# A change to a kernel

A Trainium2 kernel in raw Bass. Each change is traced through the code before it is run; then its result is given, and at the end why.

## The inputs

From the reference program:

~~~python
kernel_name = 'mk_lm_tower_d1_tok_ids256_r4_24edc1'
~~~

The reference program's inputs, by name, type and shape:

~~~text
x: int32 [64, 128]
fside_BS_t: float32 [64, 128]
L0_tok_weight: float32 [64, 256]
L0_attn_Wq: float32 [64, 512]
L0_attn_Wk: float32 [64, 512]
L0_attn_Wv: float32 [64, 512]
L0_attn_Wo: float32 [512, 64]
L0_ffn_router_w1: float32 [64, 32]
L0_ffn_router_b1: float32 [32]
L0_ffn_router_w2: float32 [32, 6]
L0_ffn_router_b2: float32 [6]
L0_ffn_expert_w1: float32 [6, 64, 64]
L0_ffn_expert_b1: float32 [6, 64]
L0_ffn_expert_w2: float32 [6, 64, 64]
L0_ffn_expert_b2: float32 [6, 64]
L0_ffn_expert_w3: float32 [6, 64, 64]
L0_ffn_expert_b3: float32 [6, 64]
~~~

## The kernel

This version passes the check below. Parts that the changes do not touch are left out, as marked.

~~~python
from contextlib import ExitStack
import concourse.bass as bass
from concourse import mybir
F32 = mybir.dt.float32
F32R = mybir.dt.float32r
BF16 = mybir.dt.bfloat16
I32 = mybir.dt.int32
ALU = mybir.AluOpType
ACT = mybir.ActivationFunctionType
AX = mybir.AxisListType
P = 128
D = 64
HEADS = 8
NV = 256
VK = NV // P
NB = 64
S = 128
E = 6
PAIRS = E // 2
EPS = 1e-5
SCALE = float(D) ** 0.5
CG = 8
NG = NV // CG
FB = 16
NF = D // FB
UG = 8
UNITS = NF * NG // UG
UPF = NG // UG
GS_RING, G2_RING, BD_RING = 3, 4, 3
UH = UG // 2
NC = 16
BH = NB // 2
BEHIND = 5
FIRST = 16
PARTS = ((0, 0, NB), (1, 0, NB), (2, 0, FIRST), (2, FIRST, NB))
HEAD_ORDER = (0, 2, 4, 6, 1, 3, 5, 7)
T_BANKS = (2, 3, 4, 0)
BANK_ORDER = (0, 2, 1, 3)
QT = 4
TB = 8
STEPS = NB // TB
TOK = TB * S
HT = TOK // 2
RT = 15
LAG = 1
Z = 3
GROWS = 2 * Z * Z * E
RING = 4
H_RING = 6
C_ID, C_IOTA, C_MASK, C_SEL, C_BM, C_TIE, C_CA, C_CB, C_END = (
    0, 128, 130, 138, 156, 161, 197, 197 + NC, 197 + 2 * NC)
A_BITS, B_BITS = 0x33, 0xCC
def home(r, m):
    return 4 * (m // 2) + 2 * r + m % 2
def build(nc, x_flat, x_t, consts, tab, wk, wqt, wvt, wo, rw1, rb1, rw2, rb2,
          w1, b1, w2, b2, w3, b3, out):
    vo_dram = nc.dram_tensor("vo_scratch", (NV, HEADS, D), F32, kind="Internal").ap()
    parts_dram = nc.dram_tensor("parts_scratch", (RING, Z * E, TOK), BF16, kind="Internal").ap()
    gate_dram = nc.dram_tensor("gate_scratch", (RING, E, TOK), F32, kind="Internal").ap()
    ids_dram = nc.dram_tensor("ids_scratch", (1, NB * S), BF16, kind="Internal").ap()
    with ExitStack() as ctx:
        def sem(name):
            return ctx.enter_context(nc.semaphore(name))
        def sb(name, shape, dt=F32, where=ctx):
            return where.enter_context(nc.sbuf_tensor(name, shape, dt))
        PS = ctx.enter_context(nc.psum_tensor("PS", [P, 8, 512], F32))
        cst = sb("cst", [P, C_END])
        ident = cst[:, C_ID:C_ID + P]
# ... lines 69 to 79 left out
        W3s = sb("W3s", [P, PAIRS, D])
        BB = sb("BB", [GROWS, 2, D], BF16)
# ... lines 82 to 84 left out
        A = sb("A", [P, NG // 2, NV], F32, att)
        VOr = sb("VOr", [P, NG // 2, D], F32, att)
        BD = [sb(f"BD{i}", [P, UH, QT, FB], F32, att) for i in range(BD_RING)]
# ... lines 88 to 109 left out
        WVO = sb("WVO", [P, HEADS, D], F32, setup)
        VOs = sb("VOs", [P, VK, HEADS * D], F32, setup)
        kT = sb("kT", [P, 4, NV], F32, setup)
        TS = sb("TS", [P, NG, CG, HEADS], F32, setup)
# ... lines 114 to 118 left out
        OH = [sb(f"OH{i}", [P, VK, TOK], BF16) for i in range(2)]
        rem_s = [sb(f"rem_s{i}", [P, VK, TB, FB]) for i in range(2)]
        H2 = [sb(f"H2{i}", [P, TB, D]) for i in range(H_RING)]
        xc = sb("xc", [P, TB, D])
        sq = sb("sq", [P, TB, D + 1])
        nrm = sb("nrm", [P, TB // 2, 2, D])
        st = sb("st", [P, 4, TB])
        X2 = [sb(f"X2{i}", [P, HT]) for i in range(RING)]
        RH = sb("RH", [P, TOK // 4])
        lg = sb("lg", [P, TB, E])
        lead, beats = sb("lead", [P, TB, E, E]), sb("beats", [P, TB, E, E])
        rank = sb("rank", [P, TB, E])
        ex, second, g1, both = (sb(n, [P, TB, E]) for n in ("ex", "second", "g1", "both"))
        gate = sb("gate", [P, D])
        rt = sb("rt", [P, 8, TB])
        GT = [sb(f"GT{i}", [TB * E, P]) for i in range(2)]
        WB = [sb(f"WB{i}", [P, PAIRS, TOK]) for i in range(RING)]
        GR = sb("GR", [TB * E, P])
        GZ = [sb(f"GZ{i}", [TB * E, Z, P], BF16) for i in range(2)]
        GP = [sb(f"GP{i}", [GROWS, HT], BF16) for i in range(RING)]
        H1 = [sb(f"H1{q}", [P, TOK]) for q in range(PAIRS)]
        H2g = [sb(f"H2g{q}", [P, TOK]) for q in range(PAIRS)]
        OT = sb("OT", [P, HT])
        Y = [sb(f"Y{i}", [P, TB, D]) for i in range(2)]
        ld_tab, ld_c, ld_x, ld_k, ld_q, ld_v, ld_o = (sem(n) for n in (
            "ld_tab", "ld_c", "ld_x", "ld_k", "ld_q", "ld_v", "ld_o"))
        ld_r, ld_w1, ld_b, ld_w2, ld_w3 = (sem(n) for n in ("ld_r", "ld_w1", "ld_b", "ld_w2", "ld_w3"))
        ln0, ln0_pool, const_ready, nT_ps, nT_sb, x_bits = (sem(n) for n in (
            "ln0", "ln0_pool", "const_ready", "nT_ps", "nT_sb", "x_bits"))
        ld_ids, ids_ok, ids_st = sem("ld_ids"), sem("ids_ok"), sem("ids_st")
        k_ps, k_act, k_dve, t_ps, t_act, t_dve = (sem(n) for n in ("k_ps", "k_act", "k_dve", "t_ps", "t_act", "t_dve"))
        wvo_ps, wvo_act, wvo_dve, vo_ps, vo_sb = (sem(n) for n in ("wvo_ps", "wvo_act", "wvo_dve", "vo_ps", "vo_sb"))
        vo_st, vo_ld = [sem(f"vo_st{k}") for k in range(VK)], [sem(f"vo_ld{k}") for k in range(VK)]
        oh_ready, cnt_ps, cnt_sb, cnt_ld = sem("oh_ready"), sem("cnt_ps"), sem("cnt_sb"), sem("cnt_ld")
        lg_ps, a_ready = sem("lg_ps"), sem("a_ready")
        bias_ps, sel_dve, bias_dve = sem("bias_ps"), sem("sel_dve"), sem("bias_dve")
        bd_ready, g_ps, gs_act, gs_dve = (sem(n) for n in ("bd_ready", "g_ps", "gs_act", "gs_dve"))
        sent = [[sem(f"sent{i}{j}") for j in range(4)] for i in range(GS_RING)]
        o_ps, o_sb, ot_ps, h_tab = (sem(n) for n in ("o_ps", "o_sb", "ot_ps", "h_tab"))
        x_ld = [sem(f"x_ld{i}") for i in range(2)]
        oh_b, h_ps, h_sb = sem("oh_b"), sem("h_ps"), sem("h_sb")
        rem_ok, mid_ok, lo_ok = (sem(n) for n in ("rem_ok", "mid_ok", "lo_ok"))
        cut_dve, cut_act, cut_pool = (sem(n) for n in ("cut_dve", "cut_act", "cut_pool"))
        ln_dve, ln_act, ln_pool = sem("ln_dve"), sem("ln_act"), sem("ln_pool")
        x_ps, x_sb, rh_ps, rh_sb = (sem(n) for n in ("x_ps", "x_sb", "rh_ps", "rh_sb"))
        nrm_half, turn_half = sem("nrm_half"), sem("turn_half")
        rl_ps, rt_dve, ex_act, gate_ready, gt_ps, gt_sb = (sem(n) for n in (
            "rl_ps", "rt_dve", "ex_act", "gate_ready", "gt_ps", "gt_sb"))
        gate_st = [sem(f"gate_st{i}") for i in range(2)]
        wb_ld = [[sem(f"wb_ld{i}{q}") for q in range(PAIRS)] for i in range(RING)]
        gp_ld = [sem(f"gp_ld{i}") for i in range(RING)]
        parts_ok, parts_st = sem("parts_ok"), [sem(f"parts_st{i}") for i in range(2)]
        lower_done = sem("lower_done")
        over_ps, over_sb = sem("over_ps"), sem("over_sb")
        l1_ps, h1_sb, l2_ps, h2_sb, l3_ps, ot_sb, y_ps, y_sb = (sem(n) for n in (
            "l1_ps", "h1_sb", "l2_ps", "h2_sb", "l3_ps", "ot_sb", "y_ps", "y_sb"))
        y_st = [sem(f"y_st{i}") for i in range(2)]
        B_G, B_LG, B_O, B_OT = 0, 4, 4, 6
        B_H, B_X, B_L1, B_L2, B_Y = 0, 1, 3, 5, 7
        C_RL = TOK // 4
        def x_load(eng, i):
            eng.dma_start(xb[i % 2][:], ids_dram[:, i * TOK:(i + 1) * TOK].broadcast_to([P, TOK]))\
               .then_inc(x_ld[i % 2], 16)
        def send_unit(eng, n):
            half = n // 2
            if half == 2 and n % 2 == 0:
                eng.wait_ge(lg_ps, UPF)
            if half == 3 and n % 2 == 0:
                eng.wait_ge(cnt_ps, 1)
            if half >= G2_RING and n % 2 == 0:
                if half % 2 == 0:
                    eng.wait_ge(lower_done, (half - G2_RING) // 2 + 1)
                else:
                    eng.wait_ge(o_ps, 4 * ((half - G2_RING) // 2 + 1))
            for m in BANK_ORDER:
                eng.wait_ge(gs_dve if m >= 2 else gs_act, 2 * n + m % 2 + 1)
                first = home(n % 2, m)
                eng.dma_start(G2[half % G2_RING][first::8, :, :],
                              Gs[n % GS_RING][:, m, :]).then_inc(sent[n % GS_RING][m], 16)
        def bank_sent(eng, n, m):
            eng.wait_ge(sent[n % GS_RING][m], 16 * (n // GS_RING + 1))
        def wb_count(s, q):
            return 32 * (s // RING + 1 - (s % RING == 0 and q == 0))
        def part_of(tab, i):
            return tab[:, :, i * TB:(i + 1) * TB, :].rearrange("p k b f -> p k (b f)")
        def upper(ap):
            return ap.bitcast(BF16).rearrange("p k b (f two) -> p k b f two", two=2)[:, :, :, :, 1]
        def last_of(ap, i):
            return ap[:, :, i * TB:(i + 1) * TB, (NF - 1) * FB:]
        def l2_bank(s, q):
            return B_L1 if (s, q) == (STEPS - 1, PAIRS - 1) else B_L2
        def two_banks(b):
            return PS[:, b:b + 2, :].rearrange("p b n -> p (b n)")
        def place(n):
            return (4 * ((n - BEHIND) // 4), (n - BEHIND) % 4) if n >= BEHIND else (0, -1)
        def part_of_table(ap, p, k):
            q, b0, b1 = PARTS[p]
            return ap[:, k, b0:b1, q * FB:(q + 1) * FB]
        def o_bank(m):
            return B_O + m % 2 if m < 4 * NF - 2 else B_G + m % 2
        def over(ap, n):
            return ap.unsqueeze(2).broadcast_to([ap.shape[0], ap.shape[1], n])
        def head_pair(ap, b):
            h = HEAD_ORDER[2 * b]
            return ap[:, :, :, h:h + 3:2].rearrange("p g c h -> p h g c")
        block = ctx.enter_context(nc.Block())
        @block.sync
        def _(sp):
            sp.dma_start(table[:], tab.rearrange("(k p) d -> p k d", p=P)).then_inc(ld_tab, 16)
            sp.dma_start(cst[:], consts).then_inc(ld_c, 16)
            sp.dma_start(wk_s[:], wk.rearrange("p (q m) -> p q m", m=P)).then_inc(ld_k, 16)
            sp.dma_start(wqt_s[:], wqt.rearrange("(q p) d -> p q d", p=P)).then_inc(ld_q, 16)
            sp.dma_start(R1[:], rw1).then_inc(ld_r, 16)
# ... lines 232 to 235 left out
            sp.dma_start(ids_dram.rearrange("o (b s) -> (o b) s", s=S), ids_b[:]).then_inc(ids_st, 16)
            sp.dma_start(W3s[:], w3.rearrange("(q p) o -> p q o", p=P)).then_inc(ld_w3, 16)
            for k in range(VK):
                sp.wait_ge(vo_sb, k + 1)
# ... lines 240 to 256 left out
            x_load(sp, 3)
            def result_out(s):
                sp.wait_ge(y_sb, s + 1)
                sp.dma_start(out[s * TB:(s + 1) * TB].rearrange("t p f -> p t f"), Y[s % 2][:]).then_inc(y_st[s % 2], 16)
            for i in range(STEPS + LAG):
                if i + 4 < STEPS:
                    sp.wait_ge(oh_b, VK * (i + 3))
                    x_load(sp, i + 4)
                if i >= 3:
                    result_out(i - 3)
                if i < STEPS:
                    sp.wait_ge(gt_sb, i + 1)
                    if i >= RING:
                        for q in range(PAIRS):
                            if wb_count(i - RING, q):
                                sp.wait_ge(wb_ld[i % RING][q], wb_count(i - RING, q))
                    sp.dma_start(gate_dram[i % RING].rearrange("e (t k) -> (e t) k", k=S),
                                 GT[i % 2][:]).then_inc(gate_st[i % 2], 16)
                    sp.wait_ge(parts_ok, 4 * (i + 1))
                    if i >= RING:
                        sp.wait_ge(gp_ld[i % RING], 32 * (i // RING))
                    sp.dma_start(parts_dram[i % RING].rearrange("(z e) (t k) -> (e t) z k", z=Z, k=S),
                                 GZ[i % 2][:]).then_inc(parts_st[i % 2], 16)
                    sp.wait_ge(gate_st[i % 2], 16 * (i // 2 + 1))
                    if i >= RING:
                        sp.wait_ge(h2_sb, PAIRS * (i - RING + 1))
                    for q in range(i == 0, PAIRS):
                        for e in range(2):
                            src = gate_dram[i % RING][2 * q + e:2 * q + e + 1].broadcast_to([D, TOK])
                            sp.dma_start(WB[i % RING][e * D:(e + 1) * D, q, :], src).then_inc(wb_ld[i % RING][q], 16)
                    sp.wait_ge(parts_st[i % 2], 16 * (i // 2 + 1))
                    if i >= RING:
                        sp.wait_ge(l3_ps, PAIRS * (i - RING + 1))
                    for u in range(2):
                        src = parts_dram[i % RING][:, u * HT:(u + 1) * HT]
                        sp.dma_start(GP[i % RING][u * Z * Z * E:(u + 1) * Z * Z * E, :],
                                     src.unsqueeze(0).broadcast_to([Z, Z * E, HT])).then_inc(gp_ld[i % RING], 16)
            for s in range(STEPS - 2, STEPS):
                result_out(s)
            for i in range(2):
                sp.wait_ge(y_st[i], 16 * (STEPS // 2))
        @block.gpsimd
        def _(pool):
            pool.memset(mhalf[:], -0.5).then_inc(const_ready, 1)
            pool.memset(sq0[:, :, D:], EPS).then_inc(const_ready, 1)
            pool.wait_ge(ln0, 4)
            pool.wait_ge(const_ready, 2)
            pool.tensor_tensor(lnt[:, 3, :], lnt[:, 1, :], mhalf[:, 0:VK], ALU.pow).then_inc(ln0_pool, 1)
            for u in range(2):
                pool.dma_start(W2s[u * D:(u + 1) * D].rearrange("h q e f -> h (q e) f"),
                               w2.rearrange("e h f -> h e f")).then_inc(ld_w2, 16)
            for n in range(UNITS):
                send_unit(pool, n)
            pool.wait_ge(o_ps, NF * 4)
            pool.wait_ge(h_tab, NF * 4 * VK)
            def cut(i):
                pool.tensor_tensor(rem_s[1][:], last_of(Htab[:], i), last_of(upper(Htab[:]), i), ALU.subtract)\
                    .then_inc(cut_pool, 1)
                pool.wait_ge(cut_pool, 3 * i - 2)
                pool.tensor_copy(last_of(Hmid[:], i), rem_s[1][:]).then_inc(cut_pool, 1)
                pool.wait_ge(cut_pool, 3 * i - 1)
                pool.tensor_tensor(last_of(Hlo[:], i), rem_s[1][:], last_of(Hmid[:], i), ALU.subtract)\
                    .then_inc(cut_pool, 1)
            def normalise(i):
                pool.wait_ge(ln_dve, 4 * i + 3)
                if i >= 3:
                    pool.wait_ge(parts_ok, 4 * (i - 1))
                else:
                    pool.wait_ge(cut_pool, (3, 9, 12)[i])
                pool.tensor_tensor(st[:, 3, :], st[:, 1, :], mhalf[:], ALU.pow).then_inc(ln_pool, 1)
            def gate_parts(i):
                n = 4 * i
                pool.wait_ge(gt_sb, i + 1)
                pool.wait_ge(ln_pool, min(i + 2, STEPS))
                pool.wait_ge(cut_pool, 3 * min(i + 3, STEPS - 1))
# ... lines 332 to 364 left out
        def _(act):
# ... lines 366 to 377 left out
            act.wait_ge(nT_ps, 1)
            act.activation(nT[:], PS[:, 6, 0:NV], ACT.Copy).then_inc(nT_sb, 1)
            for k in range(VK):
                act.wait_ge(vo_ps, k + 1)
                act.activation(VOs[:, k, :], PS[:, 6 + k, :], ACT.Copy).then_inc(vo_sb, 1)
            act.wait_ge(k_ps, 2)
            act.activation(kT[:, 1::2, :], PS[:, 1, :].rearrange("p (q c) -> p q c", c=NV), ACT.Copy).then_inc(k_act, 1)
            for b, n in ((0, 1), (1, 3)):
                act.wait_ge(t_ps, n)
# ... lines 387 to 389 left out
            def scores(r):
                act.wait_ge(lg_ps, r + 1)
                act.activation(A[:, r * UH:(r + 1) * UH, :].rearrange("p g a -> p (g a)"),
                               two_banks(B_LG + 2 * (r % 2)), ACT.Sigmoid, scale=SCALE).then_inc(a_ready, 1)
            def o_evac(m):
                act.wait_ge(o_ps, m + 1)
                if m >= 2:
                    act.wait_ge(ot_ps, m - 1)
                act.activation(O1[m % 2][:], PS[:, o_bank(m), :], ACT.Relu).then_inc(o_sb, 1)
            def middle(p, k):
                b0, b1 = PARTS[p][1:]
                act.wait_ge(rem_ok, VK * p + k + 1)
                act.activation(part_of_table(Hmid[:], p, k), rem[:, k, b0:b1], ACT.Copy).then_inc(mid_ok, 1)
            scores(0)
            scores(1)
            for n in range(UNITS):
                for j in (0, 1):
                    if n >= GS_RING:
                        bank_sent(act, n - GS_RING, j)
                    act.wait_ge(g_ps, QT * n + BANK_ORDER.index(j) + 1)
                    act.activation(Gs[n % GS_RING][:, j, :], PS[:, B_G + j, :], ACT.Copy).then_inc(gs_act, 1)
                if n + 2 < UPF:
                    scores(n + 2)
# ... lines 413 to 429 left out
            for k in range(VK):
                act.wait_ge(cut_dve, k + 1)
                act.activation(last_of(Hmid[:], 0)[:, k], rem_s[0][:, k], ACT.Copy).then_inc(cut_act, 1)
            def relu1(s, q):
                act.wait_ge(l1_ps, PAIRS * s + q + 1)
                if s >= 1:
                    act.wait_ge(l2_ps, PAIRS * (s - 1) + q + 1)
                for u in range(2):
                    ins = act.activation(H1[q][:, u * HT:(u + 1) * HT], PS[:, B_L1 + u, :], ACT.Relu,
                                         bias=b1_s[:, u, q:q + 1])
                ins.then_inc(h1_sb, 1)
            def take_h(i):
                act.wait_ge(h_ps, i + 1)
                if i >= H_RING:
                    act.wait_ge(y_sb, i - H_RING + 1)
                act.activation(H2[i % H_RING][:].rearrange("p t f -> p (t f)"), PS[:, B_H, :], ACT.Copy)\
                   .then_inc(h_sb, 1)
            def squares(i):
                act.wait_ge(ln_dve, 4 * i + 2)
                act.activation(sq[:, :, 0:D], xc[:], ACT.Square, scale=1.0 / SCALE).then_inc(ln_act, 1)
            def rows_out(i):
                act.wait_ge(x_ps, i + 1)
                if i >= RING:
                    act.wait_ge(l1_ps, PAIRS * (i - RING + 1))
                act.activation(X2[i % RING][:], PS[:, B_X + 1, :], ACT.Copy).then_inc(x_sb, 1)
            def hidden_out(i):
                act.wait_ge(rh_ps, i + 1)
                if i >= 1:
                    act.wait_ge(rl_ps, i)
                act.activation(RH[:].rearrange("p (u k) -> p u k", u=2), PS[:, B_X:B_X + 2, 0:S], ACT.Relu, bias=rb1_s[:, 0:1]).then_inc(rh_sb, 1)
            def gates_out(i):
                act.wait_ge(gt_ps, i + 1)
                if i >= 2:
                    act.wait_ge(gate_st[i % 2], 16 * (i // 2))
                    act.wait_ge(parts_ok, 4 * (i - 2) + 2)
                act.activation(GT[i % 2][:], PS[0:TB * E, B_H, 0:P], ACT.Copy).then_inc(gt_sb, 1)
            def first_pair_out(u):
                act.wait_ge(l2_ps, 1)
                act.activation(WB[0][:, 0, u * HT:(u + 1) * HT], PS[:, B_L2 + u, :], ACT.Copy).then_inc(over_sb, 1)
            act.wait_ge(ld_b, 48)
            act.wait_ge(ld_r, 64)
# ... lines 471 to 475 left out
            act.wait_ge(turn_half, 1)
            act.activation(X2[0][:, 0:HT // 2], PS[:, B_X + 1, 0:HT // 2], ACT.Copy)
            act.wait_ge(x_ps, 1)
            act.activation(X2[0][:, HT // 2:], PS[:, B_X, HT // 2:], ACT.Copy).then_inc(x_sb, 1)
            hidden_out(0)
            squares(1)
            relu1(0, 0)
            def weights(i, x):
                act.wait_ge(rt_dve, RT * i + (4, 11)[x])
                if x == 0:
                    act.activation(ex[:], ex[:], ACT.Exp).then_inc(ex_act, 1)
                else:
                    act.activation(rt[:, 5, :], rt[:, 4, :], ACT.Exp).then_inc(ex_act, 1)
            def layers_out(s):
                act.wait_ge(l3_ps, PAIRS * (s + 1))
                act.activation(OT[:], PS[:, B_Y, :], ACT.Copy).then_inc(ot_sb, 1)
            weights(0, 0)
            take_h(2)
# ... lines 494 to 509 left out
            squares(3)
            for i in range(2, STEPS + LAG):
                s = i - LAG
                if i < STEPS:
                    weights(i, 0)
                if i + 2 < STEPS:
                    take_h(i + 2)
                if 2 < i < STEPS - 1:
                    rows_out(i + 1)
                if i < STEPS:
                    weights(i, 1)
                relu1(s, 1)
                layers_out(s - 1)
                if i < STEPS:
                    gates_out(i)
                relu1(s, 2)
                if i == 2:
                    rows_out(3)
                if i + 2 < STEPS:
                    squares(i + 2)
                if i + 1 < STEPS:
                    hidden_out(i + 1)
                if s + 1 < STEPS:
                    relu1(s + 1, 0)
            layers_out(STEPS - 1)
        @block.tensor
        def _(pe):
            def warm(out, n):
                bits = mhalf[:].bitcast(BF16)[:, 1:2]
                for _ in range(n):
                    pe.matmul(out, bits.broadcast_to([P, P]), bits.broadcast_to([P, out.shape[-1]]), start=True, stop=True)
            pe.wait_ge(const_ready, 1)
            warm(PS[:, 0, :], 8)
            pe.wait_ge(ld_v, 16)
            pe.wait_ge(ld_o, 16)
            for h in range(HEADS):
                rows = slice(D * (h % 2), D * (h % 2) + D)
                for u in range(2):
                    ins = pe.matmul(PS[u * D:(u + 1) * D, 5 + 2 * (h % 2), h // 2 * D:(h // 2 + 1) * D],
                                    wvt_s[rows, h // 2, :], wo_s[rows, h // 2, :], start=True, stop=True,
                                    skip_group_check=True)
            ins.then_inc(wvo_ps, 1)
            pe.wait_ge(ld_c, 16)
            pe.wait_ge(ln0, 6)
            for k in range(VK):
                ins = pe.transpose(PS[:, 6, k * P:(k + 1) * P], nn0[:, k].rearrange("p u d -> p (u d)"), ident)
            ins.then_inc(nT_ps, 1)
            pe.wait_ge(nT_sb, 1)
            pe.wait_ge(wvo_act, 1)
            pe.wait_ge(wvo_dve, 1)
            for k in range(VK):
                rows = slice(D * k, D * k + D)
                pe.matmul(PS[:, 6 + k, :], nT[rows, k * P:(k + 1) * P], WVO[rows].rearrange("d h o -> d (h o)"),
                          start=True, stop=True).then_inc(vo_ps, 1)
            pe.wait_ge(ld_k, 16)
            for q in range(4):
                rows = slice(D * (q % 2), D * (q % 2) + D)
                ins = pe.matmul(PS[:, q % 2, (q // 2) * NV:(q // 2 + 1) * NV], wk_s[rows, q // 2, :], nT[rows, :],
                                start=True, stop=True)
                if q >= 2:
                    ins.then_inc(k_ps, 1)
# ... lines 571 to 574 left out
            for h in range(HEADS):
                rows = slice(D * (h % 2), D * (h % 2) + D)
                x = HEAD_ORDER.index(h)
                for u in range(2):
                    ins = pe.matmul(PS[u * D:(u + 1) * D, T_BANKS[x // 2], (x % 2) * NV:(x % 2 + 1) * NV],
                                    wqt_s[rows, h // 2, :], kT[rows, h // 2, :], start=True, stop=True,
                                    skip_group_check=True)
                if h % 4 >= 2:
                    ins.then_inc(t_ps, 1)
# ... lines 584 to 586 left out
            def logits(r):
# ... lines 588 to 593 left out
                for x in range(2):
                    for u in range(2):
                        for j in range(2):
                            rows = slice(D * j, D * j + D)
                            ins = pe.matmul(PS[u * D:(u + 1) * D, B_LG + 2 * (r % 2) + j, x * NV:(x + 1) * NV],
                                            TS[rows, r * UG + 2 * (2 * j + x) + u].rearrange("p c h -> p (c h)"),
                                            nT[rows, :], start=True, stop=True, skip_group_check=True)
                ins.then_inc(lg_ps, 1)
            def counts():
                pe.wait_ge(oh_ready, 2)
                pe.wait_ge(a_ready, 2)
                for b in range(BH):
                    for u in range(2):
                        ins = pe.matmul(PS[32 * u:32 * u + NC, 6, b * NC:(b + 1) * NC], OHa[:, u * BH + b, :],
                                        OHb[:, u * BH + b, :], start=True, stop=True)
                ins.then_inc(cnt_ps, 1)
            def bias():
                pe.wait_ge(sel_dve, 1)
                pe.wait_ge(ld_w3, 16)
                pe.wait_ge(a_ready, 4)
                for q in range(PAIRS):
                    ins = pe.matmul(PS[0:GROWS, 6, 0:D], selb2[:, q, :], W3s[:, q, :], start=(q == 0), stop=(q == 2))
                ins.then_inc(bias_ps, 1)
            def unit(n):
# ... lines 618 to 621 left out
                for w in range(2):
                    for x in range(UH):
                        for i in BANK_ORDER:
                            if n >= 1 and w == 0 and x == 0:
                                pe.wait_ge(gs_dve if i >= 2 else gs_act, 2 * (n - 1) + i % 2 + 1)
                            rows = slice(32 * i, 32 * i + 32)
                            ins = pe.matmul(PS[32 * x:32 * x + 32, B_G + i, w * NV:(w + 1) * NV],
# ... lines 629 to 656 left out
            def turn(m):
                pe.wait_ge(o_sb, m + 1)
                if m >= 2:
                    pe.wait_ge(h_tab, VK * (m - 1))
                for x in range(4):
                    ins = pe.transpose(PS[:, B_OT + m % 2, x * P:(x + 1) * P], O1[m % 2][:, x * P:(x + 1) * P], ident)
                ins.then_inc(ot_ps, 1)
# ... lines 664 to 708 left out
            def keep_warm(n):
                any_bits = cst[:].bitcast(BF16)
                for _ in range(n):
                    pe.matmul(PS[:, B_L1, 0:448], any_bits[:, 0:P], any_bits[:, 0:448], start=True, stop=True)
            def gather(i):
# ... lines 714 to 720 left out
                if i >= 3:
                    pe.wait_ge(gt_sb, i - 2)
                if i == 3:
                    pe.wait_ge(h2_sb, 1)
                high = upper(Htab[:])[:, :, i * TB:(i + 1) * TB].rearrange("p k b f -> p k (b f)")
                parts = (high, part_of(Hmid, i), part_of(Hlo, i))
# ... lines 727 to 749 left out
            def turn_rows(i):
                pe.wait_ge(ln_dve, 4 * i + 4)
                if i >= 1:
                    pe.wait_ge(rh_sb, i)
                    pe.wait_ge(rt_dve, RT * (i - 1) + 1)
                for j in range(TB // 2):
                    ins = pe.transpose(PS[:, B_X + 1, j * P:(j + 1) * P], nrm[:, j].rearrange("p u d -> p (u d)"), ident)
                ins.then_inc(x_ps, 1)
            def hidden(i):
                pe.wait_ge(x_sb, i + 1)
                if i == 0:
                    pe.wait_ge(ld_r, 64)
                if i >= 4:
                    pe.wait_ge(y_sb, i - 3)
                for j in range(4):
                    for u in range(2):
                        rows = slice(u * D, (u + 1) * D)
                        ins = pe.matmul(PS[32 * j:32 * j + 32, B_X + u, 0:S], R1[rows, :],
                                        X2[i % RING][rows, j * S:(j + 1) * S],
                                        start=True, stop=True, skip_group_check=True)
                ins.then_inc(rh_ps, 1)
            def router(i):
                pe.wait_ge(rh_sb, i + 1)
                for c in range(2):
                    ins = pe.matmul(PS[:, B_X + 1, C_RL + c * 4 * E:C_RL + (c + 1) * 4 * E], RH[:, c * P:(c + 1) * P], R2[:],
                                    start=True, stop=True)
                ins.then_inc(rl_ps, 1)
            def turn_gates(i):
                pe.wait_ge(gate_ready, i + 1)
                if i >= 1:
                    pe.wait_ge(gt_sb, i)
                pe.wait_ge(h_sb, min(i + 3, STEPS))
                pe.transpose(PS[0:D, B_H, 0:P], gate[:], ident).then_inc(gt_ps, 1)
            def gates_over(u):
                if u == 1:
                    pe.wait_ge(gt_sb, 1)
                for j in range(4):
                    for e in range(2):
                        ins = pe.matmul(PS[e * D:(e + 1) * D, (B_Y, B_H)[u], j * P:(j + 1) * P],
                                        gate[:, e * TB + 4 * u + j:e * TB + 4 * u + j + 1].broadcast_to([P, D]), ident,
                                        start=True, stop=True, skip_group_check=True)
                ins.then_inc(over_ps, 1)
            def layer1(s, q):
                if PAIRS * s + q >= 1:
                    pe.wait_ge(h1_sb, PAIRS * s + q)
                if s == 0 and q == 0:
                    pe.wait_ge(ld_w1, 16)
                for u, e in ((0, 0), (1, 1), (0, 1), (1, 0)):
                    rows = slice(u * D, (u + 1) * D)
                    ins = pe.matmul(PS[e * D:(e + 1) * D, B_L1 + u, :], W1s[rows, q * P + e * D:q * P + (e + 1) * D],
                                    X2[s % RING][rows, :], start=True, stop=True, skip_group_check=True)
                ins.then_inc(l1_ps, 1)
            def layer2(s, q):
                pe.wait_ge(h1_sb, PAIRS * s + q + 1)
                if s == 0 and q == 0:
                    pe.wait_ge(ld_w2, 32)
                if PAIRS * s + q == 1:
                    pe.wait_ge(over_sb, 2)
                elif PAIRS * s + q > 1 and l2_bank(s, q) == B_L2:
                    pe.wait_ge(h2_sb, PAIRS * s + q)
                for u, e in ((0, 0), (0, 1), (1, 1), (1, 0)):
                    rows = slice((u ^ e) * D, (u ^ e) * D + D)
                    ins = pe.matmul(PS[e * D:(e + 1) * D, l2_bank(s, q) + u, :], W2s[rows, q, e, :],
                                    H1[q][rows, u * HT:(u + 1) * HT], start=True, stop=True, skip_group_check=True)
                ins.then_inc(l2_ps, 1)
            def layer3(s, q):
                if q == 0 and s >= 1:
                    pe.wait_ge(ot_sb, s)
                if q == PAIRS - 1:
                    pe.wait_ge(gp_ld[s % RING], 32 * (s // RING + 1))
                    for u in range(2):
                        pe.matmul(PS[u * D:(u + 1) * D, B_Y, :], BB[:, u, :], GP[s % RING][:],
                                  start=False, stop=False, skip_group_check=True)
                pe.wait_ge(h2_sb, PAIRS * s + q + 1)
                for u in range(2):
                    ins = pe.matmul(PS[u * D:(u + 1) * D, B_Y, :], W3s[:, q, :], H2g[q][:, u * HT:(u + 1) * HT],
                                    start=(q == 0), stop=(q == PAIRS - 1), skip_group_check=True)
                ins.then_inc(l3_ps, 1)
            def turn_out(s):
                pe.wait_ge(ot_sb, s + 1)
                pe.wait_ge(rh_sb, min(s + 4, STEPS))
                if s >= 1:
                    pe.wait_ge(y_sb, s)
                for j in range(4):
                    ins = pe.transpose(PS[:, B_X, j * P:(j + 1) * P], OT[:, j * P:(j + 1) * P], ident)
                ins.then_inc(y_ps, 1)
            pe.wait_ge(gs_dve, 2 * UNITS)
            keep_warm(1)
            first_gather()
            keep_warm(3)
            gather(1)
            keep_warm(17)
            pe.wait_ge(nrm_half, 1)
            for j in range(TB // 2):
                if j == 2:
                    pe.wait_ge(ln_dve, 4)
                ins = pe.transpose(PS[:, B_X + 1 - j // 2, j * P:(j + 1) * P], nrm[:, j].rearrange("p u d -> p (u d)"), ident)
                if j == 1:
                    ins.then_inc(turn_half, 1)
            ins.then_inc(x_ps, 1)
# ... lines 850 to 865 left out
            layer1(1, 0)
            layer3(0, 0)
            turn_rows(2)
            turn_gates(1)
            hidden(2)
            layer2(0, 2)
            for i in range(2, STEPS + LAG):
                s = i - LAG
                if i >= 3:
                    turn_out(i - 3)
                if i < STEPS:
                    router(i)
                if i < STEPS - 2:
                    gather(i + 2)
                if 2 < i < STEPS - 1:
                    turn_rows(i + 1)
                layer1(s, 1)
                layer2(s, 0)
                layer3(s - 1, 1)
                layer3(s - 1, 2)
                if i < STEPS:
                    turn_gates(i)
                layer1(s, 2)
                layer2(s, 1)
                if i == 2:
                    turn_rows(3)
                    layer3(s, 0)
                if i + 1 < STEPS:
                    hidden(i + 1)
                if i != 2:
                    layer3(s, 0)
                if s + 1 < STEPS:
                    layer1(s + 1, 0)
                layer2(s, 2)
            layer3(STEPS - 1, 1)
            turn_out(STEPS - 2)
            layer3(STEPS - 1, 2)
            turn_out(STEPS - 1)
        @block.vector
        def _(dve):
            dve.wait_ge(ld_tab, 16)
            dve.tensor_reduce(lnt[:, 0, :], table[:], AX.X, ALU.add).then_inc(ln0, 1)
            dve.wait_ge(ln0, 1)
            dve.scalar_tensor_tensor(out=xc0[:], in0=lnt[:, 0, :].unsqueeze(2).broadcast_to([P, VK, D]),
                                     scalar=-1.0 / D, in1=table[:], op0=ALU.mult, op1=ALU.add).then_inc(ln0, 1)
            dve.wait_ge(ln0, 2)
            dve.scalar_tensor_tensor(out=sq0[:, :, 0:D], in0=xc0[:], scalar=1.0 / D, in1=xc0[:], op0=ALU.mult, op1=ALU.mult)\
               .then_inc(ln0, 1)
            dve.wait_ge(ln0, 3)
            dve.wait_ge(const_ready, 2)
            dve.tensor_reduce(lnt[:, 1, :], sq0[:], AX.X, ALU.add).then_inc(ln0, 1)
            dve.wait_ge(ln0_pool, 1)
            for u in range(2):
                dve.tensor_tensor(nn0[:, :, u, :], xc0[:], lnt[:, 3, :].unsqueeze(2).broadcast_to([P, VK, D]),
                                  ALU.mult).then_inc(ln0, 1)
            dve.wait_ge(ld_ids, 16)
            dve.tensor_copy(ids_b[:], ids_i[:]).then_inc(ids_ok, 1)
            dve.wait_ge(wvo_ps, 1)
            dve.tensor_copy(WVO[:, 1::2, :], PS[:, 7, 0:4 * D].rearrange("p (h o) -> p h o", o=D)).then_inc(wvo_dve, 1)
            def token_hots(n):
                oh, bits, at = ((OHa, xa, C_CA), (OHb, xc_, C_CB))[n]
                dve.wait_ge(x_bits, n + 1)
                dve.tensor_tensor(oh[:], bits[:].unsqueeze(2).broadcast_to([P, NB, NC]),
                                  cst[:, at:at + NC].unsqueeze(1).broadcast_to([P, NB, NC]), ALU.is_equal)\
                   .then_inc(oh_ready, 1)
# ... lines 931 to 942 left out
            def bias_rows():
                dve.wait_ge(ld_b, 48)
                for q in range(PAIRS):
                    ins = dve.tensor_scalar(selb2[:, q, :].rearrange("p (r e) -> p r e", e=E),
                                            cst[:, C_SEL + q * E:C_SEL + (q + 1) * E].unsqueeze(1)
                                            .broadcast_to([P, 2 * Z * Z, E]), b2_s[:, q:q + 1], None, ALU.mult)
                ins.then_inc(sel_dve, 1)
                dve.tensor_scalar(nb2_s[:], b2_s[:], -1.0, None, ALU.mult).then_inc(sel_dve, 1)
            def bd(n):
                fg, r = divmod(n, UPF)
                if fg == 0 and r % 2 == 0:
                    dve.wait_ge(vo_ld[r // 2], 32)
                if n >= BD_RING:
                    dve.wait_ge(g_ps, QT * (n - BD_RING + 1))
                vo = VOr[:, r * UH:(r + 1) * UH, fg * FB:(fg + 1) * FB]
                dve.tensor_tensor(BD[n % BD_RING][:], vo.unsqueeze(2).broadcast_to([P, UH, QT, FB]),
                                  cst[:, C_MASK:C_MASK + QT].unsqueeze(1).unsqueeze(3).broadcast_to([P, UH, QT, FB]),
                                  ALU.mult).then_inc(bd_ready, 1)
            def counts_out():
                dve.wait_ge(cnt_ps, 1)
                for u in range(2):
                    dve.tensor_copy(cnt_l[32 * u:32 * u + NC],
                                    PS[32 * u:32 * u + NC, 6, :].rearrange("a (b n) -> a n b", n=NC)).then_inc(cnt_sb, 1)
            def table_rows(m, b0=0, b1=NB):
                fg, j = divmod(m, 4)
                dve.wait_ge(ot_ps, m + 1)
                for k in range(VK):
                    o = Htab[:, k].rearrange("p b (f2 u f) -> p f2 u f b", u=2, f=FB // 2)[:, fg, :, 2 * j:2 * j + 2, :]
                    e = table[:, k].rearrange("p (f2 u f) -> p f2 u f", u=2, f=FB // 2)[:, fg, :, 2 * j:2 * j + 2]
                    src = PS[:, B_OT + m % 2, :].rearrange("p (f k u b) -> p k u f b", k=VK, u=2, b=NB)[:, k]
                    dve.tensor_tensor(o[:, :, :, b0:b1], src[:, :, :, b0:b1],
                                      e.unsqueeze(3).broadcast_to([P, 2, 2, b1 - b0]), ALU.add).then_inc(h_tab, 1)
            def mixture_weights(n):
                def column(c):
                    return cst[0:GROWS, C_BM + c:C_BM + c + 1]
                if n == 0:
                    dve.wait_ge(bias_ps, 1)
                    dve.tensor_tensor(b3f[:], PS[0:GROWS, 6, 0:D], b3_s[:], ALU.add).then_inc(bias_dve, 1)
                    dve.wait_ge(bias_dve, 1)
                    dve.tensor_copy(b3p[0][:], b3f[:]).then_inc(bias_dve, 1)
# ... lines 983 to 991 left out
                if n == 3:
                    for z in (1, 2):
                        dve.wait_ge(bias_dve, 5 + z)
                        dve.scalar_tensor_tensor(out=b3t[:], in0=b3p[z][:], scalar=column(z), in1=b3t[:],
                                                 op0=ALU.mult, op1=ALU.add).then_inc(bias_dve, 1)
                if n == 4:
                    dve.wait_ge(bias_dve, 8)
                    for u in range(2):
                        dve.tensor_scalar(BB[:, u, :], b3t[:], column(Z + u), None, ALU.mult).then_inc(bias_dve, 1)
            def remainder(p, k):
                q, b0, b1 = PARTS[p]
                dve.wait_ge(h_tab, VK * 4 * (q + 1))
                if q >= 1:
                    dve.wait_ge(lo_ok, VK * (q - 1) + k + 1)
                dve.tensor_tensor(rem[:, k, b0:b1], part_of_table(Htab[:], p, k), part_of_table(upper(Htab[:]), p, k),
                                  ALU.subtract).then_inc(rem_ok, 1)
            def low(p, k):
                b0, b1 = PARTS[p][1:]
                dve.wait_ge(mid_ok, VK * p + k + 1)
                dve.tensor_tensor(part_of_table(Hlo[:], p, k), rem[:, k, b0:b1], part_of_table(Hmid[:], p, k),
                                  ALU.subtract).then_inc(lo_ok, 1)
# ... lines 1013 to 1043 left out
            def one_hot_ids(i):
                dve.wait_ge(x_ld[i % 2], 16 * (i // 2 + 1))
                if i >= 2:
                    dve.wait_ge(h_ps, i - 1)
                for k in range(VK):
                    dve.tensor_scalar(OH[i % 2][:, k, :], xb[i % 2][:], cst[:, C_IOTA + k:C_IOTA + k + 1], None,
                                      ALU.is_equal).then_inc(oh_b, 1)
# ... lines 1051 to 1064 left out
            def cut():
                dve.wait_ge(h_tab, NF * 4 * VK)
                for k in range(VK):
                    dve.tensor_tensor(rem_s[0][:, k], last_of(Htab[:], 0)[:, k], last_of(upper(Htab[:]), 0)[:, k],
                                      ALU.subtract).then_inc(cut_dve, 1)
                for k in range(VK):
                    dve.wait_ge(cut_act, k + 1)
                    dve.tensor_tensor(last_of(Hlo[:], 0)[:, k], rem_s[0][:, k], last_of(Hmid[:], 0)[:, k], ALU.subtract)\
                       .then_inc(cut_dve, 1)
            def centre(i):
                dve.wait_ge(h_sb, i + 1)
                dve.tensor_reduce(st[:, 0, :], H2[i % H_RING][:], AX.X, ALU.add).then_inc(ln_dve, 1)
                dve.wait_ge(ln_dve, 4 * i + 1)
                dve.scalar_tensor_tensor(out=xc[:], in0=over(st[:, 0, :], D), scalar=-1.0 / D,
                                         in1=H2[i % H_RING][:], op0=ALU.mult, op1=ALU.add).then_inc(ln_dve, 1)
            def variance(i):
                dve.wait_ge(ln_act, i + 1)
                dve.tensor_reduce(st[:, 1, :], sq[:], AX.X, ALU.add).then_inc(ln_dve, 1)
            def normalise(i):
                dve.wait_ge(ln_pool, i + 1)
                if i >= 1:
                    dve.wait_ge(x_ps, i)
                dve.tensor_tensor(nrm[:].rearrange("p j u d -> p u j d"), xc[:].rearrange("p (u j) d -> p u j d", u=2),
                                  over(st[:, 3, :], D).rearrange("p (u j) d -> p u j d", u=2), ALU.mult)\
                   .then_inc(ln_dve, 1)
            def gate2(s, q):
                dve.wait_ge(l2_ps, PAIRS * s + q + 1)
                dve.wait_ge(wb_ld[s % RING][q], wb_count(s, q))
                if s >= 1:
                    dve.wait_ge(l3_ps, PAIRS * (s - 1) + q + 1)
                dve.scalar_tensor_tensor(out=H2g[q][:], in0=two_banks(l2_bank(s, q)), scalar=nb2_s[:, q:q + 1],
                                         in1=WB[s % RING][:, q, :], op0=ALU.max, op1=ALU.mult).then_inc(h2_sb, 1)
            def gate2_first():
                for u in range(2):
                    dve.wait_ge(over_ps, u + 1)
                    dve.wait_ge(over_sb, u + 1)
                    ins = dve.scalar_tensor_tensor(out=H2g[0][:, u * HT:(u + 1) * HT], in0=WB[0][:, 0, u * HT:(u + 1) * HT],
                                                   scalar=nb2_s[:, 0:1], in1=PS[:, (B_Y, B_H)[u], :],
                                                   op0=ALU.max, op1=ALU.mult)
                ins.then_inc(h2_sb, 1)
            def count_it(ins):
                ins.then_inc(rt_dve, 1)
            def then(ins, n):
                ins.then_inc(rt_dve, 1)
                dve.wait_ge(rt_dve, n)
# ... lines 1110 to 1122 left out
            def two_best(i):
                n = RT * i
                dve.wait_ge(rt_dve, n + 6)
                dve.wait_ge(ex_act, 2 * i + 1)
                count_it(dve.scalar_tensor_tensor(out=second[:], in0=rank[:], scalar=1.0, in1=ex[:],
                                                  op0=ALU.is_equal, op1=ALU.mult))
                then(dve.tensor_reduce(rt[:, 1, :], ex[:], AX.X, ALU.add), n + 8)
                count_it(dve.tensor_reduce(rt[:, 3, :], second[:], AX.X, ALU.add))
                then(dve.reciprocal(rt[:, 2, :], rt[:, 1, :]), n + 10)
                count_it(dve.scalar_tensor_tensor(out=rt[:, 4, :], in0=rt[:, 3, :], scalar=-1.0, in1=rt[:, 2, :],
                                                  op0=ALU.add, op1=ALU.mult))
            def gates(i):
# ... lines 1135 to 1144 left out
                dve.tensor_tensor(gate[:, 0:TB * E].rearrange("p (e t) -> p t e", t=TB), both[:], over(rt[:, 7, :], E),
                                  ALU.mult).then_inc(gate_ready, 1)
            def result(s):
                dve.wait_ge(y_ps, s + 1)
                if s >= 2:
                    dve.wait_ge(y_st[s % 2], 16 * (s // 2))
                dve.tensor_tensor(Y[s % 2][:].rearrange("p (u j) o -> p u j o", u=2),
                                  PS[:, B_X, :].rearrange("p (j u o) -> p u j o", u=2, o=D),
                                  H2[s % H_RING][:].rearrange("p (u j) o -> p u j o", u=2), ALU.add).then_inc(y_sb, 1)
            cut()
            dve.memset(gate[:, TB * E:D], 0.0)
# ... lines 1156 to 1188 left out
            gate2(0, 2)
            for i in range(2, STEPS + LAG):
                s = i - LAG
                if i < STEPS:
                    rank_experts(i)
                if i < STEPS:
                    two_best(i)
                if i == 2:
                    variance(3)
                if s >= 2:
                    result(s - 2)
                if i < STEPS:
                    gates(i)
                gate2(s, 0)
                if i == 2:
                    normalise(3)
                if i + 2 < STEPS:
                    centre(i + 2)
                gate2(s, 1)
                if i + 2 < STEPS:
                    variance(i + 2)
                if i + 3 < STEPS:
                    one_hot_ids(i + 3)
                gate2(s, 2)
                if i + 2 < STEPS:
                    normalise(i + 2)
            for s in range(STEPS - 2, STEPS):
                result(s)
_NAMES = ("x_flat", "x_t", "consts", "tab", "wk", "wqt", "wvt", "wo", "rw1", "rb1", "rw2", "rb2",
          "w1", "b1", "w2", "b2", "w3", "b3")
def shape_constants():
    import numpy as np
    c = np.zeros((P, C_END), np.float32)
    p = np.arange(P)
    c[:, C_ID:C_ID + P] = np.eye(P)
    for k in range(VK):
        c[:, C_IOTA + k] = p + k * P
    c[p, C_MASK + (p // HEADS) % QT] = 1
    for u in range(2):
        for z in range(Z):
            rows = slice((u * Z + z) * Z * E, (u * Z + z + 1) * Z * E)
            c[rows, C_BM + z] = 1
            c[rows, C_BM + Z + u] = 1
    for e in range(E):
        c[(e % 2) * D:(e % 2 + 1) * D, C_SEL + (e // 2) * E + e] = 1
        for f in range(E):
            c[:, C_TIE + e * E + f] = 0.0 if f < e else 1.2e-38 if f > e else 3e38
    for k in range(VK):
        for r in range(2):
            for m in range(QT):
                for i in range(4 * QT):
                    at, token = home(r, m) + 8 * i, k * P + (r * UG + 2 * (i // QT) + m // 2) * CG + m % 2 * QT + i % QT
                    c[:, C_CA + at // 8] = token & A_BITS
                    c[:, C_CB + at % 8 * VK + k] = token & B_BITS
    return c
def kernel(x, fside_BS_t, L0_tok_weight, L0_attn_Wq, L0_attn_Wk, L0_attn_Wv, L0_attn_Wo,
           L0_ffn_router_w1, L0_ffn_router_b1, L0_ffn_router_w2, L0_ffn_router_b2,
# ... lines 1246 to 1254 left out
    b3_rows = np.tile(np.asarray(L0_ffn_expert_b3), (2 * Z * Z, 1))
# ... lines 1256 to 1261 left out
    arrays = {
# ... lines 1263 to 1271 left out
        "rw1": np.tile(np.asarray(L0_ffn_router_w1), (2, 1)),
        "rb1": np.tile(np.asarray(L0_ffn_router_b1), 4).reshape(P, 1),
# ... lines 1274 to 1284 left out
    for name in _NAMES:
        arrays[name] = np.ascontiguousarray(arrays[name])
        args.append(nc.dram_tensor(name, arrays[name].shape, mybir.dt.from_np(arrays[name].dtype),
                                   kind="ExternalInput").ap())
    out = nc.dram_tensor("h_out", (NB, S, D), F32, kind="ExternalOutput").ap()
    build(nc, *args, out)
    result = run_bass_kernel_spmd(nc, [arrays], core_ids=[0])
    return result.results[0]["h_out"]
~~~

## The check

Each version is built for the chip and then run in the instruction-level simulator with its race detector on. The run must end, and the outputs must be finite and agree with the reference within bounds. A version can fail by a data race, a semaphore race, a deadlock, NaN or inf, wrong values, a read of memory that it has not written, or a refusal by the build. The simulator fills memory that was never written with NaN and refuses most reads of bytes that still belong to an earlier tile. The race detector takes semaphore waits and drains, with what follows from them, as order. Queue order serves between TensorE's matmuls and transposes, except in the row-tile case below; on another engine it does not order a compute instruction's write after an earlier compute instruction's read, whatever the distance. It also counts as data races, when nothing orders them, two engines on one PSUM bank and 32-partition quadrant, reads included; two matmuls from different row tiles of one tiling mode into one bank and quadrant; and two Pool instructions in which different Q7 cores both read or both write the same 16 partitions, the cores being counted from each operand's start partition. A wait on an engine's compute instruction covers its earlier compute instructions. Most reads of SBUF or PSUM bytes last written under another tensor's name are refused, padding included.

## Change 1, to the kernel above

~~~diff
--- before.py
+++ after.py
@@ -173,6 +173,7 @@
         l1_ps, h1_sb, l2_ps, h2_sb, l3_ps, ot_sb, y_ps, y_sb = (sem(n) for n in (
             "l1_ps", "h1_sb", "l2_ps", "h2_sb", "l3_ps", "ot_sb", "y_ps", "y_sb"))
         y_st = [sem(f"y_st{i}") for i in range(2)]
+        l3_half, ot_half, y_half, y_last = sem("l3_half"), sem("ot_half"), sem("y_half"), sem("y_last")
         B_G, B_LG, B_O, B_OT = 0, 4, 4, 6
         B_H, B_X, B_L1, B_L2, B_Y = 0, 1, 3, 5, 7
         C_RL = TOK // 4
@@ -207,6 +208,14 @@
             return ap[:, :, i * TB:(i + 1) * TB, (NF - 1) * FB:]
         def l2_bank(s, q):
             return B_L1 if (s, q) == (STEPS - 1, PAIRS - 1) else B_L2
+        def half_of_last(ap, x):
+            return ap.rearrange("p (u j) f -> p u j f", u=2)[:, :, 2 * x:2 * x + 2]
+        def half_out(u, x):
+            t0 = (STEPS - 1) * TB + u * (TB // 2) + 2 * x
+            return out[t0:t0 + 2].rearrange("t p f -> p t f")
+        def half_in(u, x):
+            j0 = u * (TB // 2) + 2 * x
+            return Y[(STEPS - 1) % 2][:, j0:j0 + 2]
         def two_banks(b):
             return PS[:, b:b + 2, :].rearrange("p b n -> p (b n)")
         def place(n):
@@ -291,10 +300,13 @@
                         src = parts_dram[i % RING][:, u * HT:(u + 1) * HT]
                         sp.dma_start(GP[i % RING][u * Z * Z * E:(u + 1) * Z * Z * E, :],
                                      src.unsqueeze(0).broadcast_to([Z, Z * E, HT])).then_inc(gp_ld[i % RING], 16)
-            for s in range(STEPS - 2, STEPS):
-                result_out(s)
-            for i in range(2):
-                sp.wait_ge(y_st[i], 16 * (STEPS // 2))
+            result_out(STEPS - 2)
+            for x in range(2):
+                sp.wait_ge(y_half, x + 1)
+                sp.dma_start(half_out(0, x), half_in(0, x)).then_inc(y_last, 16)
+            sp.wait_ge(y_st[0], 16 * (STEPS // 2))
+            sp.wait_ge(y_st[1], 16 * (STEPS // 2 - 1))
+            sp.wait_ge(y_last, 64)
         @block.gpsimd
         def _(pool):
             pool.memset(mhalf[:], -0.5).then_inc(const_ready, 1)
@@ -531,7 +543,11 @@
                     hidden_out(i + 1)
                 if s + 1 < STEPS:
                     relu1(s + 1, 0)
-            layers_out(STEPS - 1)
+            act.wait_ge(l3_ps, PAIRS * STEPS)
+            act.activation(OT[:, 0:HT // 2], PS[:, B_Y, 0:HT // 2], ACT.Copy).then_inc(ot_sb, 1)
+            for x in range(2):
+                act.wait_ge(y_half, x + 1)
+                act.dma_start(half_out(1, x), half_in(1, x)).then_inc(y_last, 16)
         @block.tensor
         def _(pe):
             def warm(out, n):
@@ -825,6 +841,27 @@
                     ins = pe.matmul(PS[u * D:(u + 1) * D, B_Y, :], W3s[:, q, :], H2g[q][:, u * HT:(u + 1) * HT],
                                     start=(q == 0), stop=(q == PAIRS - 1), skip_group_check=True)
                 ins.then_inc(l3_ps, 1)
+            def layer3_last(q):
+                s = STEPS - 1
+                if q == 0:
+                    pe.wait_ge(ot_sb, s)
+                    pe.wait_ge(gt_sb, STEPS)
+                if q == PAIRS - 1:
+                    pe.wait_ge(gp_ld[s % RING], 32 * (s // RING + 1))
+                    for x in range(2):
+                        for u in range(2):
+                            pe.matmul(PS[u * D:(u + 1) * D, (B_Y, B_H)[x], 0:HT // 2], BB[:, u, :],
+                                      GP[s % RING][:, x * HT // 2:(x + 1) * HT // 2],
+                                      start=False, stop=False, skip_group_check=True)
+                pe.wait_ge(h2_sb, PAIRS * s + q + 1)
+                for x in range(2):
+                    for u in range(2):
+                        ins = pe.matmul(PS[u * D:(u + 1) * D, (B_Y, B_H)[x], 0:HT // 2], W3s[:, q, :],
+                                        H2g[q][:, u * HT + x * HT // 2:u * HT + (x + 1) * HT // 2],
+                                        start=(q == 0), stop=(q == PAIRS - 1), skip_group_check=True)
+                    if q == PAIRS - 1 and x == 0:
+                        ins.then_inc(l3_ps, 1)
+                ins.then_inc(l3_half if q == PAIRS - 1 else l3_ps, 1)
             def turn_out(s):
                 pe.wait_ge(ot_sb, s + 1)
                 pe.wait_ge(rh_sb, min(s + 4, STEPS))
@@ -892,15 +929,24 @@
                     layer3(s, 0)
                 if i + 1 < STEPS:
                     hidden(i + 1)
-                if i != 2:
+                if 2 < i < STEPS + LAG - 1:
                     layer3(s, 0)
+                if s == STEPS - 1:
+                    layer3_last(0)
                 if s + 1 < STEPS:
                     layer1(s + 1, 0)
                 layer2(s, 2)
-            layer3(STEPS - 1, 1)
+            layer3_last(1)
             turn_out(STEPS - 2)
-            layer3(STEPS - 1, 2)
-            turn_out(STEPS - 1)
+            layer3_last(2)
+            pe.wait_ge(ot_sb, STEPS)
+            pe.wait_ge(y_sb, STEPS - 1)
+            for j in range(4):
+                if j == 2:
+                    pe.wait_ge(ot_half, 1)
+                ins = pe.transpose(PS[:, B_X + j // 2, (j % 2) * P:(j % 2 + 1) * P], OT[:, j * P:(j + 1) * P], ident)
+                if j % 2 == 1:
+                    ins.then_inc(y_ps, 1)
         @block.vector
         def _(dve):
             dve.wait_ge(ld_tab, 16)
@@ -1212,8 +1258,15 @@
                 gate2(s, 2)
                 if i + 2 < STEPS:
                     normalise(i + 2)
-            for s in range(STEPS - 2, STEPS):
-                result(s)
+            result(STEPS - 2)
+            dve.wait_ge(l3_half, 1)
+            dve.tensor_copy(OT[:, HT // 2:], PS[:, B_H, 0:HT // 2]).then_inc(ot_half, 1)
+            dve.wait_ge(y_st[(STEPS - 1) % 2], 16 * (STEPS // 2 - 1))
+            for x in range(2):
+                dve.wait_ge(y_ps, STEPS + x)
+                dve.tensor_tensor(half_of_last(Y[(STEPS - 1) % 2], x),
+                                  PS[:, B_X + x, 0:2 * P].rearrange("p (j u o) -> p u j o", u=2, o=D),
+                                  half_of_last(H2[(STEPS - 1) % H_RING], x), ALU.add).then_inc(y_half, 1)
 _NAMES = ("x_flat", "x_t", "consts", "tab", "wk", "wqt", "wvt", "wo", "rw1", "rb1", "rw2", "rb2",
           "w1", "b1", "w2", "b2", "w3", "b3")
 def shape_constants():
~~~

### Trace

1. Hunks in order.
 - New semaphores `l3_half`, `ot_half`, `y_half`, `y_last`.
 - Helpers `half_of_last`, `half_out`, `half_in` cover two time steps of each half of Y, H2 and `out`.
 - SP tail: `result_out(7)` is dropped. Two half stores are added, along with new final waits on `y_st` and `y_last`.
 - ACT tail: `layers_out(7)` becomes a 256-column copy from B_Y, then two DMAs.
 - PE: `layer3_last` accumulates in banks 7 and 0. The final transposes use banks 1 and 2.
 - PE loop: the `layer3(s, 0)` condition changes.
 - DVE tail: `result(7)` becomes an OT half copy plus two adds.

2. Constants: TB = 8, STEPS = 8, TOK = 1024, HT = 512, PAIRS = 3, LAG = 1, so the loops run i = 2..8. `if 2 < i < STEPS + LAG - 1` gives `layer3(s, 0)` for i = 3..7, s = 2..6. i = 2 keeps its own call with s = 1, and `layer3(0, 0)` precedes the loop. At i = 8, s = 7, `layer3_last(0)` runs. Each step gets q = 0 exactly once.

3. l3_ps count. Steps 0..6 give 21. `layer3_last(0)` adds 1 (22) and `layer3_last(1)` adds 1 (23). In `layer3_last(2)` the `x == 0` matmul for u = 1 makes 24, and the final one increments `l3_half`. ACT's `l3_ps >= 24` therefore passes after the last bank-7 matmul. Of the other waits, `gate2(7, 2)` needs 3*6+3 = 21, and SP needs 12 at i = 7. Both are reachable.

4. Does bank 0 still have a user when `layer3_last(0)` writes it? Users of it as `B_H` are the gather (read by `take_h`), `gates_over(1)`, and `turn_gates` (read by `gates_out`). The last pair is `turn_gates(7)` and `gates_out(7)`, which makes gt_sb 8. `pe.wait_ge(gt_sb, STEPS)` waits for exactly that. `turn_gates(7)` had itself waited `h_sb >= 8`, so the H copies are out. `gate2_first` read bank 0 before h2_sb reached 1, long past on PE. The bank is free.

5. Bank 7: `layers_out(6)` at ACT i = 8 makes ot_sb 7, and `layer3_last(0)` waits `ot_sb` 7. That ACT call needs l3_ps 21 from `layer3(6, 2)`, which PE issues earlier in i = 8. No cycle arises.

6. Accumulation bits. For q = 0, `start=True` goes to (u, x): partitions 0–63 or 64–127, bank 7 or 0. The Trainium skill's PSUM page says such a start clears the whole bank over the quadrants written. The four groups occupy four distinct bank and quadrant sets, so none clears another. q = 1, the BB matmuls and q = 2 accumulate without start. `turn_out(6)` falls between, but writes bank 1 only.

7. Slices. GP columns are x*256..x*256+256. H2g columns are u*512 + x*256 over 256, for example u = 1, x = 1 gives 768..1024. The output is 256 wide in each bank. ACT copies bank 7 to OT 0:256 and DVE copies bank 0 to OT 256:512, so OT holds the same layout as the whole copy did. GP[3] is guarded by `gp_ld` 64, i.e. 32*(7//4+1), which is two loads of two DMAs each.

8. Does writing OT overtake `turn_out(6)`, which reads all of it? Those transposes precede `layer3_last(2)` on PE. Matmuls complete in program order by the tensor engine page, and both writers wait on increments from that later call: l3_ps 24 and l3_half 1. The halves are disjoint, so ACT and DVE do not meet there. While ACT reads bank 7, PE may still write x = 1, but only in bank 0.

9. Final transposes: j = 0, 1 go to bank 1 and j = 2, 3 to bank 2. The old `rh_sb` wait is gone from this copy. `turn_out(6)` already waited rh_sb 8, covering `hidden_out(7)` and earlier ACT `rows_out` reads in bank 2. `rank_experts(7)` is partly left out, but it precedes `result(6)` on DVE, whose y_sb 7 is what `pe.wait_ge(y_sb, STEPS - 1)` takes. That wait covers earlier DVE instructions and `result(6)`'s own read of bank 1. OT halves are guarded by ot_sb 8 and ot_half 1.

10. y_ps: `turn_out(0..6)` gives 7, then j = 1 gives 8 and j = 3 gives 9. DVE waits 8 and 9. Its first add reads bank 1 while PE may write bank 2, which are different banks. The in0 view from 256 columns is (j=2, u=2, o=64), permuted to [128, 2, 2, 64]. Y and H2 views are [128, 2, 2, 64] at steps u*4 + 2x + j, the same map as the old `result`. H2[1] holds step 7, which `centre(7)` waited for.

11. `half_of_last(Y[...], x)` passes the tensor itself, without `[:]`, and calls `rearrange` on it. Would that be refused? Tensors are documented to offer `rearrange` giving an access pattern, so the expression stands. Operands start at partition 0, with one PSUM input and fp32 throughout.

12. Stores and Y reuse. Y[1] previously went out for s = 1, 3, 5, so y_st[1] reaches 48, and DVE waits 16*3 = 48. `result_out(6)` gives y_st[0] 64, matching the final wait. y_sb stops at 7, and no remaining waiter needs 8: `hidden` needs at most 4 and `take_h` at most 2. Source and target are both [128, 2, 64]; t0 is 56 + 4u + 2x, giving 56, 58, 60, 62 without overlap. SP and ACT each wait `y_half`.

13. y_last collects four DMAs from two queues in any order. The only wait is 64, the full total, so partial increments cannot satisfy it.

14. Deadlock run at the end.
 - PE `layer2(7, 2)` lets `gate2(7, 2)` pass. PE then runs `layer3_last(1)` (h2_sb 23), `turn_out(6)` (ot_sb 7, y_sb 6) and `layer3_last(2)` (h2_sb 24).
 - DVE goes from `gate2(7, 2)` to `result(6)` at y_ps 7, then l3_half, then the copy.
 - ACT's half copy needs only l3_ps 24. PE then has ot_sb 8, y_sb 7 and ot_half.
 - DVE's adds release both DMA queues. Everything ends.

15. Nothing found fails. The riskiest access is PE's start write in bank 0, closed by `pe.wait_ge(gt_sb, STEPS)`. Next is the bank 2 transpose, closed by `pe.wait_ge(y_sb, STEPS - 1)` together with the earlier rh_sb wait. The forecast is a pass, with small doubt over `rearrange` called on the tensor.

Verdict before the run: it passes the check (chance of passing: 87 in 100).

### Result

The version passed the check. It also gave the right result on a Trainium2 chip.

## Why change 1 passed

A near version failed with a data race:

~~~text
PsumBankConflict: PSUM bank conflict (core 0): Activation READ(PS) and the earlier DVE READ(PS) both use PSUM bank 7, partitions 0-31, and nothing orders them: the earlier instruction is DVE instruction #345 and engine Activation is only synchronized with DVE instructions through #343.
Prior Instruction I-3810 : DVE TensorCopy wait:S[l3_ps]>=24 out=[dt.float32@OT_set+256:[[512, 128], [1, 256]]] in=[dt.float32@PS_set+3840:[[4096, 128], [1, 256]]]  update:S[ot_half]++1
Current Instruction I-995 : ACT Activation wait:S[l3_ps]>=24 out=[dt.float32@OT_set:[[512, 128], [1, 256]]] in=[dt.float32@PS_set+3584:[[4096, 128], [1, 256]], 0, 1, 0] func=ActivationFunctionType.Copy  update:S[ot_sb]++1
~~~

From that version to this one:

~~~diff
--- before.py
+++ after.py
@@ -174,5 +174,5 @@
             "l1_ps", "h1_sb", "l2_ps", "h2_sb", "l3_ps", "ot_sb", "y_ps", "y_sb"))
         y_st = [sem(f"y_st{i}") for i in range(2)]
-        ot_half, y_half, y_last = sem("ot_half"), sem("y_half"), sem("y_last")
+        l3_half, ot_half, y_half, y_last = sem("l3_half"), sem("ot_half"), sem("y_half"), sem("y_last")
         B_G, B_LG, B_O, B_OT = 0, 4, 4, 6
         B_H, B_X, B_L1, B_L2, B_Y = 0, 1, 3, 5, 7
@@ -842,4 +842,25 @@
                                     start=(q == 0), stop=(q == PAIRS - 1), skip_group_check=True)
                 ins.then_inc(l3_ps, 1)
+            def layer3_last(q):
+                s = STEPS - 1
+                if q == 0:
+                    pe.wait_ge(ot_sb, s)
+                    pe.wait_ge(gt_sb, STEPS)
+                if q == PAIRS - 1:
+                    pe.wait_ge(gp_ld[s % RING], 32 * (s // RING + 1))
+                    for x in range(2):
+                        for u in range(2):
+                            pe.matmul(PS[u * D:(u + 1) * D, (B_Y, B_H)[x], 0:HT // 2], BB[:, u, :],
+                                      GP[s % RING][:, x * HT // 2:(x + 1) * HT // 2],
+                                      start=False, stop=False, skip_group_check=True)
+                pe.wait_ge(h2_sb, PAIRS * s + q + 1)
+                for x in range(2):
+                    for u in range(2):
+                        ins = pe.matmul(PS[u * D:(u + 1) * D, (B_Y, B_H)[x], 0:HT // 2], W3s[:, q, :],
+                                        H2g[q][:, u * HT + x * HT // 2:u * HT + (x + 1) * HT // 2],
+                                        start=(q == 0), stop=(q == PAIRS - 1), skip_group_check=True)
+                    if q == PAIRS - 1 and x == 0:
+                        ins.then_inc(l3_ps, 1)
+                ins.then_inc(l3_half if q == PAIRS - 1 else l3_ps, 1)
             def turn_out(s):
                 pe.wait_ge(ot_sb, s + 1)
@@ -909,12 +930,14 @@
                 if i + 1 < STEPS:
                     hidden(i + 1)
-                if i != 2:
+                if 2 < i < STEPS + LAG - 1:
                     layer3(s, 0)
+                if s == STEPS - 1:
+                    layer3_last(0)
                 if s + 1 < STEPS:
                     layer1(s + 1, 0)
                 layer2(s, 2)
-            layer3(STEPS - 1, 1)
+            layer3_last(1)
             turn_out(STEPS - 2)
-            layer3(STEPS - 1, 2)
+            layer3_last(2)
             pe.wait_ge(ot_sb, STEPS)
             pe.wait_ge(y_sb, STEPS - 1)
@@ -1237,6 +1260,6 @@
                     normalise(i + 2)
             result(STEPS - 2)
-            dve.wait_ge(l3_ps, PAIRS * STEPS)
-            dve.tensor_copy(OT[:, HT // 2:], PS[:, B_Y, HT // 2:]).then_inc(ot_half, 1)
+            dve.wait_ge(l3_half, 1)
+            dve.tensor_copy(OT[:, HT // 2:], PS[:, B_H, 0:HT // 2]).then_inc(ot_half, 1)
             dve.wait_ge(y_st[(STEPS - 1) % 2], 16 * (STEPS // 2 - 1))
             for x in range(2):
~~~

The weakest place is the evacuation of the last layer-3 result, which two engines share: ACT takes OT columns 0 to 255 and DVE takes 256 to 511.

In the near version both waited on `l3_ps` 24 and both read bank 7. The message gives ACT `PS_set+3584` = 7*512 and DVE `PS_set+3840` = 7*512+256. These are disjoint columns of one bank, and nothing orders the two reads.

The message, the statement of the check and the Trainium skill's PSUM page agree on the rule. Two engines on one bank and 32-partition quadrant collide, reads against reads and disjoint columns included.

Here `layer3_last` writes the halves to `(B_Y, B_H)[x]`, banks 7 and 0. DVE reads `PS[:, B_H, 0:HT // 2]` after `l3_half`, while ACT reads `PS[:, B_Y, 0:HT // 2]`. The two reads need no order. ACT may also start at `l3_ps` 24 while PE still writes x = 1, because that write goes to bank 0.

Borrowing bank 0 is safe because of `pe.wait_ge(gt_sb, STEPS)`. `gates_out(7)` is its last ACT reader, and `turn_gates(7)` had already waited for `h_sb` 8. The closing transposes split over banks 1 and 2 in the same way, so DVE's first add can overlap PE's second half.

The trace in hindsight. The forecast was right. Steps 4, 7 and 8 decide it: bank 0 is free, ACT copies bank 7 while DVE copies bank 0, and the late PE writes go only to bank 0. Recounted, l3_ps 24, h2_sb 24, y_ps 9, y_st[1] 48 and y_last 64 all agree with the code. 

The trace never asked outright whether ACT and DVE read one PSUM bank. Step 8 tested that pair only in OT, and the separation follows from the banks in step 7.

Step 9 leaned on `rank_experts`, partly left out, though a wait on DVE's `y_sb` 7 covers its earlier instructions. The result settles step 11's doubt: `rearrange` on the tensor builds.

To carry over. When an evacuation is split between ACT and DVE, check that the halves lie in different PSUM banks (or quadrants) or that a wait orders the reads; disjoint columns do not suffice. For a borrowed bank, find the wait that covers its last reader.
